# A change to a kernel

A Trainium2 kernel in raw Bass. Each change is traced through the code before it is run; then its result is given, and at the end why.

## The inputs

From the reference program:

~~~python
kernel_name = 'mk_adaln_d1_jaxref_r8_69dcf3'
~~~

The reference program's inputs, by name, type and shape:

~~~text
L0_attn_x: float32 [8, 512, 128]
L0_attn_Wq: float32 [128, 128]
L0_attn_Wk: float32 [128, 128]
L0_attn_Wv: float32 [128, 128]
L0_attn_Wo: float32 [128, 128]
L0_attn_Wg1: float32 [128, 8]
L0_attn_Wg2: float32 [8, 128]
L0_attn_ln_w: float32 [128]
L0_attn_ln_b: float32 [128]
L0_ffn_ln1_w: float32 [128]
L0_ffn_ln1_b: float32 [128]
L0_ffn_w_qkv: float32 [128, 384]
L0_ffn_w_proj: float32 [128, 128]
L0_ffn_ln2_w: float32 [128]
L0_ffn_ln2_b: float32 [128]
L0_ffn_gate_w: float32 [128, 8]
L0_ffn_gate_b: float32 [8]
L0_ffn_w1: float32 [8, 128, 512]
L0_ffn_w2: float32 [8, 512, 128]
L0_c: float32 [8, 128]
L0_wmod: float32 [128, 768]
~~~

## The kernel

This version passes the check below. Parts that the changes do not touch are left out, as marked.

~~~python
from contextlib import ExitStack
import numpy as np
import concourse.bass as bass
from concourse import mybir
F32 = mybir.dt.float32
F32R = mybir.dt.float32r
ALU = mybir.AluOpType
ACT = mybir.ActivationFunctionType
AX = mybir.AxisListType.X
P = 128
HEADS = 16
HD = P // HEADS
E = 8
LN_X, LN_ATTN, LN_X1, LN_H, LN_X2 = range(5)
LNS = 5
STEPS = 73
EPS = 1e-5
HG = 4
HJ = HEADS // HG
QR = 32
TABLE = {}
_at = 0
for _name, _n in (("ident", P), ("causal", P), ("blockdiag", P), ("head_mask", HEADS), ("cos", 4 * HD),
                  ("sin", 4 * HD), ("k_sel", 3), ("q_sel", 3), ("quad_mask", HJ), ("rank", E)):
    TABLE[_name] = (_at, _n)
    _at += _n
TABLE_COLS = _at
def constants(tokens):
    t = np.zeros((P, TABLE_COLS), np.float32)
    def put(name, values):
        a, n = TABLE[name]
        t[:, a:a + n] = np.asarray(values, np.float32).reshape(P, n)
# ... lines 33 to 45 left out
    put("q_sel", np.stack([np.choose(block, [1, -1, 1, 0]), np.choose(block, [0, 1, 0, 0]), 0 * p], -1))
    put("quad_mask", p[:, None] // QR == np.arange(HJ)[None, :])
    put("rank", np.broadcast_to(np.arange(E) - E, (P, E)))
    return t
def build(nc, a, out, scratch):
    B, S, D = a["x"].shape
    NT = S // P
    HID = a["w1"].shape[2]
    HT = HID // P
    NQ = HG * HJ * NT
    SCALE = float(1.0 / np.sqrt(HD))
    assert D == P and S == 512 and HT == 4 and NT == 4
    with ExitStack() as ctx:
        def sb(name, shape, dt=F32):
            return ctx.enter_context(nc.sbuf_tensor(name, shape, dt))
        def sem(name):
            return ctx.enter_context(nc.semaphore(name))
        table = sb("table", [P, TABLE_COLS])
        def const(name):
            s, n = TABLE[name]
            return table[:, s:s + n]
        ident = const("ident")
# ... lines 68 to 73 left out
        proj_w = sb("proj_w", [P, P])
        router_w = sb("router_w", [P, E])
        router_b = sb("router_b", [P, E])
        w1 = sb("w1", [P, E, HID])
        w2 = sb("w2", [P, E, HT, P])
        ln_cols = sb("ln_cols", [P, 6])
        minus_half = sb("minus_half", [P, NT])
        cT = sb("cT", [P, B])
        cth = sb("cth", [P, B])
        mod = sb("mod", [B, 6 * P])
# ... lines 84 to 90 left out
        norm = sb("norm", [P, NT, P])
        h = sb("h", [P, NT, P])
        hT = sb("hT", [P, S])
# ... lines 94 to 97 left out
        qT = sb("qT", [P, S])
        kT = sb("kT", [P, S])
        exps = sb("exps", [P, 3, HJ, 2, S])
        last_slot = exps[:, 2].rearrange("p b c d -> p (b c d)")
        scores_m = last_slot[:, 0:16 * P].rearrange("p (a h n) -> p a h n", a=2, h=8)
        tanh_qk, silu_qk = (last_slot[:, a:a + 2 * P * NT].rearrange("p (t n) -> p t n", t=NT)
                            for a in (16 * P, 16 * P + 2 * P * NT))
        acc = last_slot[:, 0:NT * P].rearrange("p (t n) -> p t n", t=NT)
        q_blocks = exps[:, :, :, :, :].rearrange("p a b c d -> p (a b c d)")[:, 0:NT * HEADS * P]\
            .rearrange("p (c h n) -> p c h n", c=NT, h=HEADS)
        state = sb("state", [P, 3, P])
        x1 = sb("x1", [P, NT, P])
        vones = sb("vones", [P, NT, HEADS, QR])
# ... lines 111 to 117 left out
        yT = sb("yT", [P, HG, S])
        recip = sb("recip", [P, NT, HEADS])
        logits = sb("logits", [P, NT, E])
        best = sb("best", [P, NT])
        onehot = sb("onehot", [P, NT, E])
        gelu = exps[:, 0:2].rearrange("p a b c d -> p a (b c d)")[:, :, 0:HT * S]\
            .rearrange("p a (t n) -> p a t n", t=HT)
        y_out = sb("y_out", [P, NT, P])
        bank = ctx.enter_context(nc.psum_tensor("bank", [P, 8, S], F32))
        loaded = sem("loaded")
        prepared = sem("prepared")
        silu_c = sem("silu_c")
        mod_mm = sem("mod_mm")
        mod_step = sem("mod_step")
        mod_ready = sem("mod_ready")
        mod_stored = sem("mod_stored")
        x_landed = sem("x_landed")
        mod_landed = sem("mod_landed")
        dve_step = sem("dve_step")
# ... lines 137 to 162 left out
        x1_ready = sem("x1_ready")
# ... lines 164 to 179 left out
        y_transposed = sem("y_transposed")
        y_ready = sem("y_ready")
        logits_mm = sem("logits_mm")
        up_mm = sem("up_mm")
        gelu_ready = sem("gelu_ready")
        down_mm = sem("down_mm")
        picked = sem("picked")
        y_final = sem("y_final")
        stored = sem("stored")
        N_FIRST, N_LOADS = 16, 17
        U = NQ // 2
        LAG_S2 = 16 + 8
        LAG_PV = 12
        block = ctx.enter_context(nc.Block())
        @block.sync
        def _(sp):
            def load(dst, src):
                sp.dma_start(dst, src).then_inc(loaded, 16)
            load(table[:, :], a["table"])
            load(cT[:, :], a["cT"])
            load(w1[:, 0:2, :].rearrange("p e n -> p (e n)")[:, 0:6 * P], a["wmod"])
            for n, name in enumerate(("Wq", "Wk", "Wv")):
                load(attn_w[:, n * P:(n + 1) * P], a[name])
            load(gate1_w[:, :], a["Wg1"])
            load(gate2_w[:, :], a["Wg2"])
            load(attn_wo[:, :], a["Wo"])
            load(msa_w[:, :], a["w_qkv"])
            load(proj_w[:, :], a["w_proj"])
            load(router_w[:, :], a["gate_w"])
            load(router_b[:, :], a["gate_b"].unsqueeze(0).broadcast_to([P, E]))
            load(ln_cols[:, :], a["ln_cols"])
            load(w1[:, 2:E, :], a["w1"][2:E].rearrange("e p n -> p e n"))
            load(w2[:, :, :, :], a["w2"].rearrange("e (t p) n -> p e t n", p=P))
            sp.wait_ge(mod_mm, 1)
            load(w1[:, 0:2, :], a["w1"][0:2].rearrange("e p n -> p e n"))
            sp.wait_ge(mod_ready, 1)
            sp.dma_start(scratch, mod[:, :]).then_inc(mod_stored, 16)
            sp.wait_ge(mod_stored, 16)
            with sp.Fori(0, B) as i:
                sp.wait_ge(x1_ready, i)
                sp.dma_start(x[:, :, :], a["x"][bass.ds(i, 1)].rearrange("a (t p) d -> p (a t) d", p=P))\
                    .then_inc(x_landed, 16)
                sp.wait_ge(y_final, i)
                sp.dma_start(mod_bc[:, :, :], scratch[bass.ds(i, 1)].rearrange("a (m d) -> a m d", d=P)
                             .broadcast_to([P, 6, P])).then_inc(mod_landed, 16)
                for g in range(HG):
                    sp.wait_ge(shiftT_ready, i * HG + g + 1)
                    for j in range(HJ):
                        r = QR * j + 3 * HD
                        sp.dma_start(q_quads[r:r + 2, g, j, :].bitcast(F32), shiftT[2 * j:2 * j + 2, g, :].bitcast(F32))\
                            .then_inc(shift_landed, 16)
                sp.wait_ge(y_final, i + 1)
                sp.dma_start(out[bass.ds(i, 1)].rearrange("a (t p) d -> p (a t) d", p=P), y_out[:, :, :])\
                    .then_inc(stored, 16)
            sp.wait_ge(stored, 16 * B)
        @block.gpsimd
        def _(pool):
            nc.gpsimd.memset(minus_half[:, :], -0.5).then_inc(prepared, 1)
            pool.wait_ge(loaded, 16 * N_LOADS)
            with pool.Fori(0, B) as i:
                def rsqrt(n):
                    pool.wait_ge(var_ready, i * LNS + n + 1)
                    nc.gpsimd.tensor_tensor(rstd[:, :], vareps[:, :], minus_half[:, :], ALU.pow)\
                        .then_inc(rstd_ready, 1)
                def modulate(n, scale, bias):
                    pool.wait_ge(norm_ready, i * LNS + (LN_X, LN_X1)[n] + 1)
                    nc.gpsimd.tensor_tensor(h[:, :, :], norm[:, :, :],
                                            mod_bc[:, scale, :].unsqueeze(1).broadcast_to([P, NT, P]), ALU.mult)\
                        .then_inc(pool_step, 1)
                    pool.wait_ge(pool_step, i * 2 + n + 1)
                    nc.gpsimd.tensor_tensor(h[:, :, :], h[:, :, :],
                                            mod_bc[:, bias, :].unsqueeze(1).broadcast_to([P, NT, P]), ALU.add)\
                        .then_inc(h_ready, 1)
                rsqrt(LN_X)
                modulate(0, 1, 0)
                pool.wait_ge(qT_ready, i + 1)
                for c in range(NT):
                    nc.gpsimd.tensor_tensor(q_blocks[:, c], qT[:, c * P:(c + 1) * P].unsqueeze(1)
                                            .broadcast_to([P, HEADS, P]),
                                            const("head_mask").unsqueeze(2).broadcast_to([P, HEADS, P]), ALU.mult)\
                        .then_inc(blocks_ready, 1)
                rsqrt(LN_ATTN)
                rsqrt(LN_X1)
                modulate(1, 4, 3)
                rsqrt(LN_H)
                for g in range(HG):
                    pool.wait_ge(parts_ready, i * 2 * HG + 2 * g + 2)
                    nc.gpsimd.tensor_tensor(q_quads[:, g], kq_parts[:, 2 * g + 1, :].bitcast(F32).unsqueeze(1)
                                            .broadcast_to([P, HJ, S]),
                                            const("quad_mask").unsqueeze(2).broadcast_to([P, HJ, S]), ALU.mult)\
                        .then_inc(quads_ready, 1)
                rsqrt(LN_X2)
        @block.scalar
        def _(act):
            act.wait_ge(loaded, 16 * N_FIRST)
            nc.scalar.activation(cth[:, :], cT[:, :], ACT.Tanh, scale=0.5).then_inc(silu_c, 1)
            with act.Fori(0, B) as i:
                def copy_T(n, w, b):
                    act.wait_ge(transposed, i * 5 + n + 1)
                    nc.scalar.activation(hT[:, :], bank[:, 7, :], ACT.Identity, scale=w, bias=b)\
                        .then_inc(hT_ready, 1)
                copy_T(0, 1.0, 0.0)
                act.wait_ge(qkv_mm, i + 1)
                nc.scalar.activation(tanh_qk[:, :, :], bank[:, 2:6, 0:2 * P], ACT.Tanh, scale=0.5)\
                    .then_inc(tanh_ready, 1)
                act.wait_ge(gate_mm, i + 1)
                nc.scalar.activation(tanh_gate[:, :, :].rearrange("p t n -> p (t n)"), bank[:, 7, :], ACT.Tanh,
                                     scale=0.5).then_inc(gate_ready, 1)
                act.wait_ge(qk_transposed, i + 1)
                nc.scalar.activation(qT[:, :], bank[:, 0, :], ACT.Identity).then_inc(qT_ready, 1)
                nc.scalar.activation(kT[:, :], bank[:, 1, :], ACT.Identity).then_inc(kT_ready, 1)
                copy_T(1, ln_cols[:, 0:1], ln_cols[:, 1:2])
                copy_T(2, ln_cols[:, 2:3], ln_cols[:, 3:4])
                for r in range(2 * HG):
                    act.wait_ge(qkproj_mm, i * 2 * HG + r + 1)
                    if r >= 2:
                        act.wait_ge(parts_ready, i * 2 * HG + r - 1)
                    s = const(("k_sel", "q_sel")[r % 2])
                    nc.scalar.activation(rounded[:, r % 2, :], bank[:, 2 + r % 4, :], ACT.Identity,
                                         scale=s[:, 0:1], bias=s[:, 2:3]).then_inc(rounded_ready, 1)
                def copy_y(g):
                    act.wait_ge(pv_mm, i * 2 * HG + 2 * g + 2)
                    nc.scalar.activation(yT[:, g, :], bank[:, 6, :], ACT.Identity).then_inc(yT_ready, 1)
                for u in range(U):
                    grp, j = u // HJ, u % HJ
                    act.wait_ge(s2_mm, i * U + u + 1)
                    if j == 0 and grp >= 3:
                        act.wait_ge(pv_mm, i * 2 * HG + grp - 2)
                    nc.scalar.activation(exps[:, grp % 3, j], bank[:, 2 + 2 * (u % 2):4 + 2 * (u % 2), :],
                                         ACT.Exp, scale=SCALE).then_inc(exp_ready, 1)
                    if u >= 12 and u % 8 == 4:
                        copy_y((u - 12) // 8)
                copy_y(HG - 1)
                copy_T(3, 1.0, 0.0)
                copy_T(4, ln_cols[:, 4:5], ln_cols[:, 5:6])
                for r in range(E * HT):
                    e, t = divmod(r, HT)
                    act.wait_ge(up_mm, i * E * HT + r + 1)
                    if t == 0 and e >= 2:
                        act.wait_ge(down_mm, i * E + e - 1)
                    nc.scalar.activation(gelu[:, e % 2, t, :], bank[:, 2 + r % 4, :], ACT.Gelu_apprx_tanh)\
                        .then_inc(gelu_ready, 1)
        @block.tensor
        def _(pe):
            mm = nc.tensor.matmul
            pe.wait_ge(silu_c, 2)
            wmod = w1[:, 0:2, :].rearrange("p e n -> p (e n)")
            mm(bank[0:B, 0, :], cth[:, :], wmod[:, 0:S], start=True, stop=True)
            mm(bank[0:B, 1, 0:2 * P], cth[:, :], wmod[:, S:6 * P], start=True, stop=True).then_inc(mod_mm, 1)
            pe.wait_ge(loaded, 16 * N_LOADS)
            pe.wait_ge(prepared, 12)
            with pe.Fori(0, B) as i:
                def tile(T, t):
                    return T[:, t * P:(t + 1) * P]
                def transpose_tiles(b, src, signal):
                    for t in range(NT):
                        last = nc.tensor.transpose(tile(bank[:, b, :], t), src(t), ident)
                    if signal is not None:
                        last.then_inc(signal, 1)
# ... lines 339 to 343 left out
                last.then_inc(qkv_mm, 1)
                mm(bank[0:HD, 6, :], gate1_w[:, :], hT[:, :], start=True, stop=True).then_inc(g1_mm, 1)
                pe.wait_ge(g1_ready, i + 1)
                for t in range(NT):
# ... lines 348 to 406 left out
                def k_part(g):
                    return kq_parts[:, 2 * g, :]
                def max_scores(a):
                    g, j, t = a // (HJ * NT), a // NT % HJ, a % NT
                    if j == t == 0:
                        pe.wait_ge(quads_ready, i * HG + g + 1)
                    if a >= 2:
                        pe.wait_ge(max_taken, i * NQ + a - 1)
                    mm(bank[:, a % 2, :], tile(q_quads[:, g, j], t), k_part(g), start=True, stop=True)\
                        .then_inc(max_mm, 1)
                def shift_rows(g):
                    pe.wait_ge(shift_ready, i * HG + g + 1)
                    if g >= 1:
                        pe.wait_ge(shiftT_ready, i * HG + g)
                    for t in range(NT):
                        last = mm(tile(bank[0:2 * HJ, 7, :], t), shift[:, g, t].rearrange("p j s -> p (j s)"),
                                  ident, start=True, stop=True)
                    last.then_inc(shift_mm, 1)
                def shifted_scores(m):
                    u, n = divmod(m, 2)
                    g, half, j = u // 8, u // 4 % 2, u % 4
                    if m % 16 == 0:
                        pe.wait_ge(shift_landed, i * 16 * HG * HJ + 16 * HJ * (g + 1))
                    if u >= 2 and n == 0:
                        pe.wait_ge(exp_ready, i * U + u - 1)
                    last = mm(bank[:, 2 + 2 * (u % 2) + n, :], tile(k_part(g), 2 * half + n), q_quads[:, g, j],
                              start=True, stop=True)
                    if n == 1:
                        last.then_inc(s2_mm, 1)
# ... lines 436 to 471 left out
                for t in range(NT):
                    last = mm(bank[:, 1, t * E:(t + 1) * E], tile(hT, t), router_w[:, :], start=True, stop=True)
                last.then_inc(logits_mm, 1)
                def up(e):
                    for t in range(HT):
                        r = e * HT + t
                        if r >= 4:
                            pe.wait_ge(gelu_ready, i * E * HT + r - 3)
                        mm(bank[:, 2 + r % 4, :], w1[:, e, t * P:(t + 1) * P], hT[:, :], start=True, stop=True)\
                            .then_inc(up_mm, 1)
                def down(e):
                    pe.wait_ge(gelu_ready, i * E * HT + (e + 1) * HT)
                    if e >= 2:
                        pe.wait_ge(picked, i * E + e - 1)
                    for t in range(NT):
                        for n in range(HT):
                            last = mm(tile(bank[:, 6 + e % 2, :], t), tile(gelu[:, e % 2, n], t), w2[:, e, n, :],
                                      start=n == 0, stop=n == HT - 1)
                    last.then_inc(down_mm, 1)
                up(0)
                for e in range(E):
                    if e + 1 < E:
                        up(e + 1)
                    down(e)
        @block.vector
        def _(dve):
            V = nc.vector
            dve.wait_ge(silu_c, 1)
            V.scalar_tensor_tensor(cth[:, :], cth[:, :], 1.0, cT[:, :], ALU.add, ALU.mult).then_inc(silu_c, 1)
            V.memset(rep_w[:, :, :, :, :, :].rearrange("p a b c d e -> p (a b c d e)"), 0.0).then_inc(prepared, 1)
            V.memset(vones[:, :, :, :].rearrange("p a b c -> p (a b c)"), 0.0).then_inc(prepared, 1)
            dve.wait_ge(prepared, 3)
            V.memset(vones[:, :, :, HD:HD + 1].rearrange("p a b c -> p (a b c)"), 1.0).then_inc(prepared, 1)
            for part in range(2):
                for g in range(HG):
                    src = msa_w[:, part * P + g * QR:part * P + (g + 1) * QR].rearrange("p (j d) -> p j d", d=HD)
                    V.tensor_copy(rep_w[:, part, g, :, 0:3, :], src.unsqueeze(2).broadcast_to([P, HJ, 3, HD]))\
                        .then_inc(prepared, 1)
            dve.wait_ge(mod_mm, 1)
            V.tensor_scalar(mod[:, 0:S], bank[0:B, 0, :], 0.5, None, ALU.mult).then_inc(mod_step, 1)
            V.tensor_scalar(mod[:, S:6 * P], bank[0:B, 1, 0:2 * P], 0.5, None, ALU.mult).then_inc(mod_step, 1)
            dve.wait_ge(mod_step, 2)
            for n, m in enumerate((1, 4)):
                V.tensor_scalar(mod[:, m * P:(m + 1) * P], mod[:, m * P:(m + 1) * P], 1.0, None, ALU.add)\
                    .then_inc(mod_step, 1)
            for n, m in enumerate((2, 5)):
                V.tensor_scalar(modt[:, m * P:(m + 1) * P], mod[:, m * P:(m + 1) * P], 0.0, 2.0, ALU.is_ge,
                                ALU.mult).then_inc(mod_step, 1)
            for n, m in enumerate((2, 5)):
                gate = mod[:, m * P:(m + 1) * P]
                dve.wait_ge(mod_step, 6 + 3 * n)
                V.scalar_tensor_tensor(gate, gate, -1.0, gate, ALU.mult, ALU.max).then_inc(mod_step, 1)
                dve.wait_ge(mod_step, 7 + 3 * n)
                V.tensor_scalar(gate, gate, 0.25, None, ALU.max).then_inc(mod_step, 1)
                dve.wait_ge(mod_step, 8 + 3 * n)
                V.scalar_tensor_tensor(gate, modt[:, m * P:(m + 1) * P], -1.0, gate, ALU.add, ALU.mult)\
                    .then_inc(mod_step, 1)
            dve.wait_ge(mod_step, 12)
            V.engine_nop().then_inc(mod_ready, 1)
            dve.wait_ge(prepared, 12)
            with dve.Fori(0, B) as i:
                steps = [0]
                def step(instruction):
                    steps[0] += 1
                    instruction.then_inc(dve_step, 1)
                def settle():
                    dve.wait_ge(dve_step, i * STEPS + steps[0])
                def layer_norm(n, src, eps):
                    for t in range(NT):
                        step(V.bn_stats(stats[:, t, :], src[:, t, :]))
                    settle()
                    (mean_e, var_e), (mean_o, var_o) = ((stats[:, :, n], stats[:, :, n + 1]) for n in (1, 4))
                    mean, diff, var = (moments[:, n, :] for n in range(3))
                    step(V.tensor_tensor(mean, mean_e, mean_o, ALU.add))
                    step(V.tensor_tensor(diff, mean_e, mean_o, ALU.subtract))
                    step(V.tensor_tensor(var, var_e, var_o, ALU.add))
                    settle()
                    step(V.tensor_scalar(mean, mean, 0.5, None, ALU.mult))
                    step(V.tensor_tensor(diff, diff, diff, ALU.mult))
                    step(V.tensor_scalar(var, var, 1.0 / P, eps, ALU.mult, ALU.add))
                    settle()
                    V.scalar_tensor_tensor(vareps[:, :], diff, 0.25, var, ALU.mult, ALU.add).then_inc(var_ready, 1)
                    dve.wait_ge(rstd_ready, i * LNS + n + 1)
                    for t in range(NT):
                        last = V.tensor_scalar(norm[:, t, :], src[:, t, :], mean[:, t:t + 1], rstd[:, t:t + 1],
                                               ALU.subtract, ALU.mult)
                    last.then_inc(norm_ready, 1)
# ... lines 559 to 580 left out
                def add_state(c):
                    dve.wait_ge(state_mm, i * (NT - 1) + c + 1)
                    masked = V.tensor_tensor(state[:, c, :], bank[:, 6, 0:P], const("blockdiag"), ALU.mult)
                    if c == 0:
                        masked.then_inc(state_ready, 1)
                    else:
                        step(masked)
                        settle()
                        V.tensor_tensor(state[:, c, :], state[:, c, :], state[:, c - 1, :], ALU.add)\
                            .then_inc(state_ready, 1)
                def gate_chunk(c):
                    dve.wait_ge(attn_mm, i * 2 * NT + 2 * c + 2)
                    V.scalar_tensor_tensor(h[:, c, :], tanh_gate[:, c, :], 1.0, bank[:, c % 2, 0:P],
                                           ALU.add, ALU.mult).then_inc(gated, 1)
# ... lines 595 to 609 left out
                layer_norm(LN_ATTN, h, 4 * EPS)
                def scaled(n, dst, src, m, plus):
                    step(V.tensor_tensor(dst[:, :, :], src, mod_bc[:, m, :].unsqueeze(1).broadcast_to([P, NT, P]),
                                         ALU.mult))
                    settle()
                    return V.tensor_tensor(dst[:, :, :], dst[:, :, :], plus[:, :, :], ALU.add)
                def tiles(b):
                    return bank[:, b, :].rearrange("p (t n) -> p t n", n=P)
                dve.wait_ge(out_mm, i * 2 + 1)
                scaled(0, x1, tiles(0), 2, x).then_inc(x1_ready, 1)
                dve.wait_ge(x1_ready, i + 1)
                layer_norm(LN_X1, x1, EPS)
                dve.wait_ge(h_ready, i * 2 + 2)
                layer_norm(LN_H, h, EPS)
# ... lines 624 to 632 left out
                def split_maxima(g):
                    dve.wait_ge(max_taken, i * NQ + 16 * (g + 1))
                    step(V.tensor_copy(negmax_hi[:, g], negmax[:, g]))
                    settle()
                    hi = negmax_hi[:, g].bitcast(F32).rearrange("p j t -> p t j")
                    step(V.tensor_copy(shift[:, g, :, :, 0], hi))
                    V.tensor_tensor(shift[:, g, :, :, 1], negmax[:, g].rearrange("p j t -> p t j"), hi,
                                    ALU.subtract).then_inc(shift_ready, 1)
                def copy_shift(g):
                    dve.wait_ge(shift_mm, i * HG + g + 1)
                    V.tensor_copy(shiftT[:, g, :], bank[0:2 * HJ, 7, :]).then_inc(shiftT_ready, 1)
                for a in range(NQ):
                    g, j, t = a // (HJ * NT), a // NT % HJ, a % NT
# ... lines 646 to 660 left out
                dve.wait_ge(out_mm, i * 2 + 2)
                V.tensor_tensor(h[:, :, :], tiles(0), h[:, :, :], ALU.add).then_inc(x2_ready, 1)
                dve.wait_ge(x2_ready, i + 1)
                layer_norm(LN_X2, h, EPS)
# ... lines 665 to 675 left out
                settle()
                step(V.tensor_reduce(best[:, :], onehot[:, :, :], AX, ALU.min))
                settle()
                step(V.tensor_tensor(onehot[:, :, :], rank_bc, best_bc, ALU.is_equal))
                settle()
                for e in range(E):
                    dve.wait_ge(down_mm, i * E + e + 1)
                    for t in range(NT):
                        last = V.scalar_tensor_tensor(acc[:, t, :], tiles(6 + e % 2)[:, t, :], onehot[:, t, e:e + 1],
                                                      (h if e == 0 else acc)[:, t, :], ALU.mult, ALU.add)
                    last.then_inc(picked, 1)
                    dve.wait_ge(picked, i * E + e + 1)
                dve.wait_ge(stored, 16 * i)
                scaled(1, y_out, acc[:, :, :], 5, x1).then_inc(y_final, 1)
                assert steps[0] == STEPS, steps
def kernel(**inputs):
    import concourse.bacc as bacc
    from concourse.bass_utils import run_bass_kernel_spmd
    g = {k: np.ascontiguousarray(v) for k, v in inputs.items()}
    x = g["L0_attn_x"]
    arrays = {"x": x, "table": constants(x.shape[1]), "cT": np.ascontiguousarray(g["L0_c"].T), "wmod": g["L0_wmod"],
              "ln_cols": np.ascontiguousarray(np.stack([g[k] for k in (
                  "L0_attn_ln_w", "L0_attn_ln_b", "L0_ffn_ln1_w", "L0_ffn_ln1_b", "L0_ffn_ln2_w",
                  "L0_ffn_ln2_b")], axis=1))}
    for k in ("Wq", "Wk", "Wv", "Wo", "Wg1", "Wg2"):
        arrays[k] = g["L0_attn_" + k]
    for k in ("w_qkv", "w_proj", "gate_w", "gate_b", "w1", "w2"):
        arrays[k] = g["L0_ffn_" + k]
    nc = bacc.Bacc("TRN2", target_bir_lowering=False, num_devices=1)
    aps = {k: nc.dram_tensor("in_" + k, v.shape, F32, kind="ExternalInput").ap() for k, v in arrays.items()}
    out = nc.dram_tensor("out_0", x.shape, F32, kind="ExternalOutput").ap()
    scratch = nc.dram_tensor("modulation", (x.shape[0], 6 * P), F32).ap()
    build(nc, aps, out, scratch)
    r = run_bass_kernel_spmd(nc, [{"in_" + k: v for k, v in arrays.items()}], core_ids=[0])
    return r.results[0]["out_0"]
~~~

## The check

Each version is built for the chip and then run in the instruction-level simulator with its race detector on. The run must end, and the outputs must be finite and agree with the reference within bounds. A version can fail by a data race, a semaphore race, a deadlock, NaN or inf, wrong values, a read of memory that it has not written, or a refusal by the build. The simulator fills memory that was never written with NaN and refuses most reads of bytes that still belong to an earlier tile.

## Change 1, to the kernel above

~~~diff
--- before.py
+++ after.py
@@ -4,6 +4,7 @@
 from concourse import mybir
 F32 = mybir.dt.float32
 F32R = mybir.dt.float32r
+U32 = mybir.dt.uint32
 ALU = mybir.AluOpType
 ACT = mybir.ActivationFunctionType
 AX = mybir.AxisListType.X
@@ -13,15 +14,19 @@
 E = 8
 LN_X, LN_ATTN, LN_X1, LN_H, LN_X2 = range(5)
 LNS = 5
-STEPS = 73
+STEPS = 74
 EPS = 1e-5
 HG = 4
 HJ = HEADS // HG
 QR = 32
+TILES = 32
+SLOT_TILES = TILES + E
+RING = 4
 TABLE = {}
 _at = 0
 for _name, _n in (("ident", P), ("causal", P), ("blockdiag", P), ("head_mask", HEADS), ("cos", 4 * HD),
-                  ("sin", 4 * HD), ("k_sel", 3), ("q_sel", 3), ("quad_mask", HJ), ("rank", E)):
+                  ("sin", 4 * HD), ("k_sel", 3), ("q_sel", 3), ("quad_mask", HJ), ("rank", E), ("ones", P),
+                  ("tile_starts", TILES), ("slot_tiles", SLOT_TILES), ("before", E * E), ("upto", E * E)):
     TABLE[_name] = (_at, _n)
     _at += _n
 TABLE_COLS = _at
@@ -46,15 +51,21 @@
     put("q_sel", np.stack([np.choose(block, [1, -1, 1, 0]), np.choose(block, [0, 1, 0, 0]), 0 * p], -1))
     put("quad_mask", p[:, None] // QR == np.arange(HJ)[None, :])
     put("rank", np.broadcast_to(np.arange(E) - E, (P, E)))
+    put("ones", np.ones((P, P)))
+    put("tile_starts", np.broadcast_to(P * np.arange(TILES), (P, TILES)))
+    put("slot_tiles", np.broadcast_to(np.arange(SLOT_TILES), (P, SLOT_TILES)))
+    e = np.arange(E)
+    put("before", np.broadcast_to((e[None, :] < e[:, None]).reshape(-1), (P, E * E)))
+    put("upto", np.broadcast_to((e[None, :] <= e[:, None]).reshape(-1), (P, E * E)))
     return t
-def build(nc, a, out, scratch):
+def build(nc, a, out, scratch, residual, z_slots, y_slots):
     B, S, D = a["x"].shape
     NT = S // P
     HID = a["w1"].shape[2]
     HT = HID // P
     NQ = HG * HJ * NT
     SCALE = float(1.0 / np.sqrt(HD))
-    assert D == P and S == 512 and HT == 4 and NT == 4
+    assert D == P and S == 512 and HT == 4 and NT == 4 and B * NT == TILES and SLOT_TILES % RING == 0
     with ExitStack() as ctx:
         def sb(name, shape, dt=F32):
             return ctx.enter_context(nc.sbuf_tensor(name, shape, dt))
@@ -74,8 +85,6 @@
         proj_w = sb("proj_w", [P, P])
         router_w = sb("router_w", [P, E])
         router_b = sb("router_b", [P, E])
-        w1 = sb("w1", [P, E, HID])
-        w2 = sb("w2", [P, E, HT, P])
         ln_cols = sb("ln_cols", [P, 6])
         minus_half = sb("minus_half", [P, NT])
         cT = sb("cT", [P, B])
@@ -98,11 +107,15 @@
         qT = sb("qT", [P, S])
         kT = sb("kT", [P, S])
         exps = sb("exps", [P, 3, HJ, 2, S])
+        wide = exps[:, :, :, :, :].rearrange("p a b c d -> p (a b c d)")
+        wmod = wide[:, 0:6 * P]
+        w1 = wide[:, 0:E * HID].rearrange("p (e n) -> p e n", e=E)
+        w2 = wide[:, E * HID:2 * E * HID].rearrange("p (e t n) -> p e t n", e=E, t=HT)
+        residual_in = wide[:, 2 * E * HID:2 * E * HID + TILES * P].rearrange("p (t n) -> p t n", n=P)
         last_slot = exps[:, 2].rearrange("p b c d -> p (b c d)")
         scores_m = last_slot[:, 0:16 * P].rearrange("p (a h n) -> p a h n", a=2, h=8)
         tanh_qk, silu_qk = (last_slot[:, a:a + 2 * P * NT].rearrange("p (t n) -> p t n", t=NT)
                             for a in (16 * P, 16 * P + 2 * P * NT))
-        acc = last_slot[:, 0:NT * P].rearrange("p (t n) -> p t n", t=NT)
         q_blocks = exps[:, :, :, :, :].rearrange("p a b c d -> p (a b c d)")[:, 0:NT * HEADS * P]\
             .rearrange("p (c h n) -> p c h n", c=NT, h=HEADS)
         state = sb("state", [P, 3, P])
@@ -120,9 +133,31 @@
         logits = sb("logits", [P, NT, E])
         best = sb("best", [P, NT])
         onehot = sb("onehot", [P, NT, E])
-        gelu = exps[:, 0:2].rearrange("p a b c d -> p a (b c d)")[:, :, 0:HT * S]\
-            .rearrange("p a (t n) -> p a t n", t=HT)
         y_out = sb("y_out", [P, NT, P])
+        onehots = sb("onehots", [P, TILES, E])
+        z_all = sb("z_all", [P, TILES, P])
+        y_all = z_all
+        totals = sb("totals", [P, 2, TILES, E])
+        counts = sb("counts", [P, E])
+        over = sb("over", [P, E, TILES])
+        tiles_of = sb("tiles_of", [P, E])
+        square = sb("square", [P, E, E])
+        starts = sb("starts", [P, E])
+        ends = sb("ends", [P, E])
+        place = sb("place", [P, TILES, E])
+        slot_f = sb("slot_f", [P, TILES])
+        slot = sb("slot", [P, TILES], U32)
+        past = sb("past", [P, SLOT_TILES, E])
+        expert_f = sb("expert_f", [P, SLOT_TILES])
+        expert = sb("expert", [P, SLOT_TILES], U32)
+        zeros = sb("zeros", [P, P])
+        z_in = sb("z_in", [P, RING, P])
+        zT = sb("zT", [P, 2, P])
+        gelu = yT[:, 0:2]
+        geluT = yT[:, 2:4]
+        y_tile = sb("y_tile", [P, RING, P])
+        gate_b_rows = vones[:, :, :, :].rearrange("p a b c -> p (a b c)")[:, 0:B * P]\
+            .rearrange("p (b n) -> p b n", b=B)
         bank = ctx.enter_context(nc.psum_tensor("bank", [P, 8, S], F32))
         loaded = sem("loaded")
         prepared = sem("prepared")
@@ -130,7 +165,6 @@
         mod_mm = sem("mod_mm")
         mod_step = sem("mod_step")
         mod_ready = sem("mod_ready")
-        mod_stored = sem("mod_stored")
         x_landed = sem("x_landed")
         mod_landed = sem("mod_landed")
         dve_step = sem("dve_step")
@@ -180,13 +214,31 @@
         y_transposed = sem("y_transposed")
         y_ready = sem("y_ready")
         logits_mm = sem("logits_mm")
+        kept = sem("kept")
+        stored = sem("stored")
+        zeroed = sem("zeroed")
+        counted = sem("counted")
+        route_step = sem("route_step")
+        slots_ready = sem("slots_ready")
+        experts_ready = sem("experts_ready")
+        scattered = sem("scattered")
+        w_loaded = sem("w_loaded")
+        residual_landed = sem("residual_landed")
+        z_landed = sem("z_landed")
+        z_mm = sem("z_mm")
+        zT_done = sem("zT_done")
         up_mm = sem("up_mm")
-        gelu_ready = sem("gelu_ready")
+        gelu_done = sem("gelu_done")
+        gelu_mm = sem("gelu_mm")
+        geluT_done = sem("geluT_done")
         down_mm = sem("down_mm")
-        picked = sem("picked")
-        y_final = sem("y_final")
-        stored = sem("stored")
-        N_FIRST, N_LOADS = 16, 17
+        y_done = sem("y_done")
+        y_stored = sem("y_stored")
+        gathered = sem("gathered")
+        final_step = sem("final_step")
+        row_done = sem("row_done")
+        out_stored = sem("out_stored")
+        N_LOADS = 14
         U = NQ // 2
         LAG_S2 = 16 + 8
         LAG_PV = 12
@@ -197,7 +249,7 @@
                 sp.dma_start(dst, src).then_inc(loaded, 16)
             load(table[:, :], a["table"])
             load(cT[:, :], a["cT"])
-            load(w1[:, 0:2, :].rearrange("p e n -> p (e n)")[:, 0:6 * P], a["wmod"])
+            load(wmod, a["wmod"])
             for n, name in enumerate(("Wq", "Wk", "Wv")):
                 load(attn_w[:, n * P:(n + 1) * P], a[name])
             load(gate1_w[:, :], a["Wg1"])
@@ -208,18 +260,14 @@
             load(router_w[:, :], a["gate_w"])
             load(router_b[:, :], a["gate_b"].unsqueeze(0).broadcast_to([P, E]))
             load(ln_cols[:, :], a["ln_cols"])
-            load(w1[:, 2:E, :], a["w1"][2:E].rearrange("e p n -> p e n"))
-            load(w2[:, :, :, :], a["w2"].rearrange("e (t p) n -> p e t n", p=P))
-            sp.wait_ge(mod_mm, 1)
-            load(w1[:, 0:2, :], a["w1"][0:2].rearrange("e p n -> p e n"))
             sp.wait_ge(mod_ready, 1)
-            sp.dma_start(scratch, mod[:, :]).then_inc(mod_stored, 16)
-            sp.wait_ge(mod_stored, 16)
+            sp.dma_start(scratch, mod[:, :]).then_inc(stored, 16)
+            sp.wait_ge(stored, 16)
             with sp.Fori(0, B) as i:
-                sp.wait_ge(x1_ready, i)
+                sp.wait_ge(x1_ready, i + 1)
                 sp.dma_start(x[:, :, :], a["x"][bass.ds(i, 1)].rearrange("a (t p) d -> p (a t) d", p=P))\
                     .then_inc(x_landed, 16)
-                sp.wait_ge(y_final, i)
+                sp.wait_ge(kept, i + 1)
                 sp.dma_start(mod_bc[:, :, :], scratch[bass.ds(i, 1)].rearrange("a (m d) -> a m d", d=P)
                              .broadcast_to([P, 6, P])).then_inc(mod_landed, 16)
                 for g in range(HG):
@@ -228,13 +276,40 @@
                         r = QR * j + 3 * HD
                         sp.dma_start(q_quads[r:r + 2, g, j, :].bitcast(F32), shiftT[2 * j:2 * j + 2, g, :].bitcast(F32))\
                             .then_inc(shift_landed, 16)
-                sp.wait_ge(y_final, i + 1)
-                sp.dma_start(out[bass.ds(i, 1)].rearrange("a (t p) d -> p (a t) d", p=P), y_out[:, :, :])\
+                sp.wait_ge(kept, i + 2)
+                sp.dma_start(residual[bass.ds(i, 1)].rearrange("a (t p) d -> p (a t) d", p=P), y_out[:, :, :])\
                     .then_inc(stored, 16)
-            sp.wait_ge(stored, 16 * B)
+            sp.wait_ge(kept, B + 1)
+            sp.dma_start(w1, a["w1"].rearrange("e p n -> p e n")).then_inc(w_loaded, 16)
+            sp.dma_start(w2, a["w2"].rearrange("e (t p) n -> p e t n", p=P)).then_inc(w_loaded, 16)
+            sp.wait_ge(stored, 16 * (B + 1))
+            sp.dma_start(residual_in, residual.rearrange("b (t p) d -> p (b t) d", p=P)).then_inc(residual_landed, 16)
+            sp.dma_start(gate_b_rows, scratch[:, 5 * P:6 * P].unsqueeze(0).broadcast_to([P, B, P]))\
+                .then_inc(residual_landed, 16)
+            sp.wait_ge(scattered, 16 * TILES)
+            def load_z(n, ring):
+                sp.dma_start(z_in[:, ring, :], z_slots[bass.ds(n * P, P), :]).then_inc(z_landed, 16)
+            def store_y(n, ring):
+                sp.wait_ge(y_done, n + 1)
+                sp.dma_start(y_slots[bass.ds(n * P, P), :], y_tile[:, ring, :]).then_inc(y_stored, 16)
+            for n in range(RING):
+                load_z(n, n)
+            with sp.Fori(1, SLOT_TILES // RING) as k:
+                for r in range(RING):
+                    sp.wait_ge(z_mm, (k - 1) * RING + r + 1)
+                    load_z(k * RING + r, r)
+                    store_y((k - 1) * RING + r, r)
+            for n in range(SLOT_TILES - RING, SLOT_TILES):
+                store_y(n, n % RING)
+            for b in range(B):
+                sp.wait_ge(row_done, b + 1)
+                sp.dma_start(out[b].rearrange("(t p) d -> p t d", p=P), y_all[:, b * NT:(b + 1) * NT, :])\
+                    .then_inc(out_stored, 16)
+            sp.wait_ge(out_stored, 16 * B)
         @block.gpsimd
         def _(pool):
             nc.gpsimd.memset(minus_half[:, :], -0.5).then_inc(prepared, 1)
+            nc.gpsimd.memset(zeros[:, :], 0.0).then_inc(zeroed, 1)
             pool.wait_ge(loaded, 16 * N_LOADS)
             with pool.Fori(0, B) as i:
                 def rsqrt(n):
@@ -269,9 +344,22 @@
                                             const("quad_mask").unsqueeze(2).broadcast_to([P, HJ, S]), ALU.mult)\
                         .then_inc(quads_ready, 1)
                 rsqrt(LN_X2)
+            pool.wait_ge(slots_ready, 1)
+            pool.wait_ge(zeroed, 17)
+            for t in range(TILES):
+                pool.indirect_dma_start(z_slots, bass.IndirectOffsetOnAxis(ap=slot[:, t:t + 1], axis=0),
+                                        z_all[:, t, :], None).then_inc(scattered, 16)
+            pool.wait_ge(y_stored, 16 * SLOT_TILES)
+            for t in range(TILES):
+                pool.indirect_dma_start(y_all[:, t, :], None, y_slots,
+                                        bass.IndirectOffsetOnAxis(ap=slot[:, t:t + 1], axis=0))\
+                    .then_inc(gathered, 16)
         @block.scalar
         def _(act):
-            act.wait_ge(loaded, 16 * N_FIRST)
+            act.wait_ge(zeroed, 1)
+            act.dma_start(z_slots.rearrange("(t p) d -> p t d", p=P),
+                          zeros[:, :].unsqueeze(1).broadcast_to([P, SLOT_TILES, P])).then_inc(zeroed, 16)
+            act.wait_ge(loaded, 16 * N_LOADS)
             nc.scalar.activation(cth[:, :], cT[:, :], ACT.Tanh, scale=0.5).then_inc(silu_c, 1)
             with act.Fori(0, B) as i:
                 def copy_T(n, w, b):
@@ -312,18 +400,30 @@
                 copy_y(HG - 1)
                 copy_T(3, 1.0, 0.0)
                 copy_T(4, ln_cols[:, 4:5], ln_cols[:, 5:6])
-                for r in range(E * HT):
-                    e, t = divmod(r, HT)
-                    act.wait_ge(up_mm, i * E * HT + r + 1)
-                    if t == 0 and e >= 2:
-                        act.wait_ge(down_mm, i * E + e - 1)
-                    nc.scalar.activation(gelu[:, e % 2, t, :], bank[:, 2 + r % 4, :], ACT.Gelu_apprx_tanh)\
-                        .then_inc(gelu_ready, 1)
+            def copy_z(n, r):
+                act.wait_ge(z_mm, n + 1)
+                nc.scalar.activation(zT[:, r % 2, :], bank[:, r % 2, 0:P], ACT.Identity, scale=ln_cols[:, 4:5],
+                                     bias=ln_cols[:, 5:6]).then_inc(zT_done, 1)
+            def activate(n, r):
+                act.wait_ge(up_mm, n + 1)
+                nc.scalar.activation(gelu[:, r % 2], bank[:, 2 + r % 2, :], ACT.Gelu_apprx_tanh)\
+                    .then_inc(gelu_done, 1)
+            copy_z(0, 0)
+            for n in range(RING):
+                copy_z(n + 1, n + 1)
+                activate(n, n)
+            with act.Fori(1, SLOT_TILES // RING - 1) as k:
+                for r in range(RING):
+                    copy_z(k * RING + r + 1, r + 1)
+                    activate(k * RING + r, r)
+            for n in range(SLOT_TILES - RING, SLOT_TILES):
+                if n + 1 < SLOT_TILES:
+                    copy_z(n + 1, n + 1)
+                activate(n, n)
         @block.tensor
         def _(pe):
             mm = nc.tensor.matmul
             pe.wait_ge(silu_c, 2)
-            wmod = w1[:, 0:2, :].rearrange("p e n -> p (e n)")
             mm(bank[0:B, 0, :], cth[:, :], wmod[:, 0:S], start=True, stop=True)
             mm(bank[0:B, 1, 0:2 * P], cth[:, :], wmod[:, S:6 * P], start=True, stop=True).then_inc(mod_mm, 1)
             pe.wait_ge(loaded, 16 * N_LOADS)
@@ -472,27 +572,62 @@
                 for t in range(NT):
                     last = mm(bank[:, 1, t * E:(t + 1) * E], tile(hT, t), router_w[:, :], start=True, stop=True)
                 last.then_inc(logits_mm, 1)
-                def up(e):
-                    for t in range(HT):
-                        r = e * HT + t
-                        if r >= 4:
-                            pe.wait_ge(gelu_ready, i * E * HT + r - 3)
-                        mm(bank[:, 2 + r % 4, :], w1[:, e, t * P:(t + 1) * P], hT[:, :], start=True, stop=True)\
-                            .then_inc(up_mm, 1)
-                def down(e):
-                    pe.wait_ge(gelu_ready, i * E * HT + (e + 1) * HT)
-                    if e >= 2:
-                        pe.wait_ge(picked, i * E + e - 1)
-                    for t in range(NT):
-                        for n in range(HT):
-                            last = mm(tile(bank[:, 6 + e % 2, :], t), tile(gelu[:, e % 2, n], t), w2[:, e, n, :],
-                                      start=n == 0, stop=n == HT - 1)
-                    last.then_inc(down_mm, 1)
-                up(0)
-                for e in range(E):
-                    if e + 1 < E:
-                        up(e + 1)
-                    down(e)
+            pe.wait_ge(kept, B + 1)
+            flat = onehots[:, :, :].rearrange("p t e -> p (t e)")
+            mm(bank[:, 0, 0:TILES * E], const("causal"), flat, start=True, stop=True)
+            mm(bank[:, 1, 0:TILES * E], const("ones"), flat, start=True, stop=True).then_inc(counted, 1)
+            def transpose_z(n, r):
+                pe.wait_ge(z_landed, 16 * (n + 1))
+                nc.tensor.transpose(bank[:, r % 2, 0:P], z_in[:, r % RING, :], ident).then_inc(z_mm, 1)
+            def expert_of(n):
+                return pe.value_load(expert[0:1, bass.ds(n, 1)], min_val=0, max_val=E - 1)
+            def up(n, r, first):
+                e = expert_of(n)
+                pe.wait_ge(zT_done, n + 1)
+                if not first:
+                    pe.wait_ge(gelu_done, n - 1)
+                mm(bank[:, 2 + r % 2, :], zT[:, r % 2, :], w1[:, bass.ds(e, 1), :]
+                   .rearrange("p a n -> p (a n)"), start=True, stop=True).then_inc(up_mm, 1)
+            def transpose_gelu(n, r):
+                pe.wait_ge(gelu_done, n + 1)
+                for t in range(HT):
+                    last = nc.tensor.transpose(bank[:, 4 + r % 2, t * P:(t + 1) * P],
+                                               gelu[:, r % 2, t * P:(t + 1) * P], ident)
+                last.then_inc(gelu_mm, 1)
+            def down(n, r, first):
+                e = expert_of(n)
+                pe.wait_ge(geluT_done, n + 1)
+                if not first:
+                    pe.wait_ge(y_done, n - 1)
+                for t in range(HT):
+                    last = mm(bank[:, 6 + r % 2, 0:P], geluT[:, r % 2, t * P:(t + 1) * P],
+                              w2[:, bass.ds(e, 1), t, :].rearrange("p a n -> p (a n)"),
+                              start=t == 0, stop=t == HT - 1)
+                last.then_inc(down_mm, 1)
+            pe.wait_ge(experts_ready, 1)
+            pe.wait_ge(w_loaded, 32)
+            transpose_z(0, 0)
+            for n in range(RING):
+                transpose_z(n + 1, n + 1)
+                up(n, n, n < 2)
+                if n >= 1:
+                    transpose_gelu(n - 1, n - 1)
+                if n >= 2:
+                    down(n - 2, n - 2, n < 4)
+            with pe.Fori(1, SLOT_TILES // RING - 1) as k:
+                for r in range(RING):
+                    transpose_z(k * RING + r + 1, r + 1)
+                    up(k * RING + r, r, False)
+                    transpose_gelu(k * RING + r - 1, r - 1)
+                    down(k * RING + r - 2, r - 2, False)
+            for n in range(SLOT_TILES - RING, SLOT_TILES + 2):
+                if n + 1 < SLOT_TILES:
+                    transpose_z(n + 1, n + 1)
+                if n < SLOT_TILES:
+                    up(n, n, False)
+                if n - 1 < SLOT_TILES:
+                    transpose_gelu(n - 1, n - 1)
+                down(n - 2, n - 2, False)
         @block.vector
         def _(dve):
             V = nc.vector
@@ -527,7 +662,9 @@
                 V.scalar_tensor_tensor(gate, modt[:, m * P:(m + 1) * P], -1.0, gate, ALU.add, ALU.mult)\
                     .then_inc(mod_step, 1)
             dve.wait_ge(mod_step, 12)
-            V.engine_nop().then_inc(mod_ready, 1)
+            V.memset(y_out[:, 0, 0:1], 0.0).then_inc(x1_ready, 1)
+            V.memset(y_out[:, 0, 1:2], 0.0).then_inc(kept, 1)
+            V.memset(y_out[:, 0, 2:3], 0.0).then_inc(mod_ready, 1)
             dve.wait_ge(prepared, 12)
             with dve.Fori(0, B) as i:
                 steps = [0]
@@ -617,7 +754,7 @@
                     return bank[:, b, :].rearrange("p (t n) -> p t n", n=P)
                 dve.wait_ge(out_mm, i * 2 + 1)
                 scaled(0, x1, tiles(0), 2, x).then_inc(x1_ready, 1)
-                dve.wait_ge(x1_ready, i + 1)
+                dve.wait_ge(x1_ready, i + 2)
                 layer_norm(LN_X1, x1, EPS)
                 dve.wait_ge(h_ready, i * 2 + 2)
                 layer_norm(LN_H, h, EPS)
@@ -676,18 +813,78 @@
                 settle()
                 step(V.tensor_reduce(best[:, :], onehot[:, :, :], AX, ALU.min))
                 settle()
-                step(V.tensor_tensor(onehot[:, :, :], rank_bc, best_bc, ALU.is_equal))
+                step(V.tensor_tensor(onehots[:, bass.ds(i * NT, NT), :], rank_bc, best_bc, ALU.is_equal))
+                step(V.tensor_copy(z_all[:, bass.ds(i * NT, NT), :], norm[:, :, :]))
+                dve.wait_ge(stored, 16 * i + 16)
+                scaled(1, y_out, h[:, :, :], 5, x1).then_inc(kept, 1)
                 settle()
-                for e in range(E):
-                    dve.wait_ge(down_mm, i * E + e + 1)
-                    for t in range(NT):
-                        last = V.scalar_tensor_tensor(acc[:, t, :], tiles(6 + e % 2)[:, t, :], onehot[:, t, e:e + 1],
-                                                      (h if e == 0 else acc)[:, t, :], ALU.mult, ALU.add)
-                    last.then_inc(picked, 1)
-                    dve.wait_ge(picked, i * E + e + 1)
-                dve.wait_ge(stored, 16 * i)
-                scaled(1, y_out, acc[:, :, :], 5, x1).then_inc(y_final, 1)
+                dve.wait_ge(kept, i + 2)
                 assert steps[0] == STEPS, steps
+            count = [0]
+            def route(instruction):
+                count[0] += 1
+                instruction.then_inc(route_step, 1)
+                dve.wait_ge(route_step, count[0])
+            def by_tile(b):
+                return bank[:, b, 0:TILES * E].rearrange("p (t e) -> p t e", e=E)
+            dve.wait_ge(counted, 1)
+            route(V.tensor_copy(totals[:, 0], by_tile(1)))
+            src, ahead = 0, 1
+            while ahead < TILES:
+                V.tensor_copy(totals[:, 1 - src, 0:ahead], totals[:, src, 0:ahead])\
+                    .then_inc(route_step, 1)
+                count[0] += 1
+                route(V.tensor_tensor(totals[:, 1 - src, ahead:TILES], totals[:, src, ahead:TILES],
+                                      totals[:, src, 0:TILES - ahead], ALU.add))
+                src, ahead = 1 - src, 2 * ahead
+            inclusive = totals[:, src]
+            route(V.tensor_tensor(over[:, :, :], inclusive[:, TILES - 1, :].unsqueeze(2).broadcast_to([P, E, TILES]),
+                                  const("tile_starts").unsqueeze(1).broadcast_to([P, E, TILES]), ALU.is_gt))
+            route(V.tensor_reduce(tiles_of[:, :], over[:, :, :], AX, ALU.add))
+            for name, sums in (("before", starts), ("upto", ends)):
+                route(V.tensor_tensor(square[:, :, :], tiles_of[:, :].unsqueeze(1).broadcast_to([P, E, E]),
+                                      const(name).rearrange("p (a b) -> p a b", b=E), ALU.mult))
+                route(V.tensor_reduce(sums[:, :], square[:, :, :], AX, ALU.add))
+            route(V.tensor_tensor(past[:, :, :], const("slot_tiles").unsqueeze(2).broadcast_to([P, SLOT_TILES, E]),
+                                  ends[:, :].unsqueeze(1).broadcast_to([P, SLOT_TILES, E]), ALU.is_ge))
+            route(V.tensor_reduce(expert_f[:, :], past[:, :, :], AX, ALU.add))
+            V.tensor_scalar(expert[:, :], expert_f[:, :], float(E - 1), None, ALU.min).then_inc(experts_ready, 1)
+            route(V.tensor_scalar(starts[:, :], starts[:, :], float(P), -1.0, ALU.mult, ALU.add))
+            route(V.tensor_tensor(place[:, :, :], by_tile(0), inclusive, ALU.add))
+            route(V.tensor_tensor(place[:, :, :], place[:, :, :], by_tile(1), ALU.subtract))
+            route(V.tensor_tensor(place[:, :, :], place[:, :, :],
+                                  starts[:, :].unsqueeze(1).broadcast_to([P, TILES, E]), ALU.add))
+            route(V.tensor_tensor(place[:, :, :], place[:, :, :], onehots[:, :, :], ALU.mult))
+            route(V.tensor_reduce(slot_f[:, :], place[:, :, :], AX, ALU.add))
+            V.tensor_scalar(slot[:, :], slot_f[:, :], 0.0, float(SLOT_TILES * P - 1), ALU.max, ALU.min)\
+                .then_inc(slots_ready, 1)
+            def copy_geluT(n, r):
+                dve.wait_ge(gelu_mm, n + 1)
+                V.tensor_copy(geluT[:, r % 2], bank[:, 4 + r % 2, :]).then_inc(geluT_done, 1)
+            def copy_y(n, r, first):
+                dve.wait_ge(down_mm, n + 1)
+                if not first:
+                    dve.wait_ge(y_stored, 16 * (n + 1 - RING))
+                V.tensor_copy(y_tile[:, r % RING, :], bank[:, 6 + r % 2, 0:P]).then_inc(y_done, 1)
+            for n in range(2 * RING):
+                copy_geluT(n, n)
+                if n >= 1:
+                    copy_y(n - 1, n - 1, n <= RING)
+            with dve.Fori(2, SLOT_TILES // RING) as k:
+                for r in range(RING):
+                    copy_geluT(k * RING + r, r)
+                    copy_y(k * RING + r - 1, r - 1, False)
+            copy_y(SLOT_TILES - 1, SLOT_TILES - 1, False)
+            dve.wait_ge(residual_landed, 32)
+            for b in range(B):
+                rows = slice(b * NT, (b + 1) * NT)
+                dve.wait_ge(gathered, 16 * NT * (b + 1))
+                V.tensor_tensor(y_all[:, rows, :], y_all[:, rows, :],
+                                gate_b_rows[:, b, :].unsqueeze(1).broadcast_to([P, NT, P]), ALU.mult)\
+                    .then_inc(final_step, 1)
+                dve.wait_ge(final_step, b + 1)
+                V.tensor_tensor(y_all[:, rows, :], y_all[:, rows, :], residual_in[:, rows, :], ALU.add)\
+                    .then_inc(row_done, 1)
 def kernel(**inputs):
     import concourse.bacc as bacc
     from concourse.bass_utils import run_bass_kernel_spmd
@@ -705,6 +902,8 @@
     aps = {k: nc.dram_tensor("in_" + k, v.shape, F32, kind="ExternalInput").ap() for k, v in arrays.items()}
     out = nc.dram_tensor("out_0", x.shape, F32, kind="ExternalOutput").ap()
     scratch = nc.dram_tensor("modulation", (x.shape[0], 6 * P), F32).ap()
-    build(nc, aps, out, scratch)
+    residual = nc.dram_tensor("residual", x.shape, F32).ap()
+    z_slots, y_slots = (nc.dram_tensor(n, (SLOT_TILES * P, P), F32).ap() for n in ("z_slots", "y_slots"))
+    build(nc, aps, out, scratch, residual, z_slots, y_slots)
     r = run_bass_kernel_spmd(nc, [{"in_" + k: v for k, v in arrays.items()}], core_ids=[0])
     return r.results[0]["out_0"]
~~~

### Trace

1. Hunks in order.
- Header: `U32`, `STEPS` 73→74, `TILES=32`, `SLOT_TILES=40`, `RING=4`, and five new table columns groups.
- `build`: new DRAM `residual`, `z_slots`, `y_slots`. `w1`, `w2`, `wmod` and `residual_in` become views of `exps`, and `acc` and the old `gelu` go.
- New SBUF: `onehots`, `z_all`=`y_all`, routing tiles, `z_in`, `zT`, `y_tile`. `gelu`/`geluT` alias `yT`, and `gate_b_rows` aliases `vones`.
- Semaphores: `picked`, `y_final`, `gelu_ready`, `mod_stored` leave; about twenty arrive. `N_LOADS`=14.
- SP: late weight loads, a ring of z loads and y stores, final stores. Pool: 32 scatters, 32 gathers. ACT: zeroing DMA, ring of `copy_z`/`activate`.
- PE: expert loop leaves the batch loop; a dynamic-expert ring over banks 0 to 7 arrives. DVE: primed counters, routing, ring copies, final combine.

2. Space. `w1`+`w2` free 32 KiB. Added: `z_all` 16 KiB, `totals` 2, `z_in` 2, `y_tile` 2, `past` 1.25, `onehots`, `over`, `place`, `zT` 1 each, table 328×4 B = 1.3, `zeros` 0.5 and small ones. That is under 32 KiB, so the total shrinks. `exps` holds 3·4·2·512 = 12288 floats; the views use 4096+4096+4096, an exact fit. `gate_b_rows` needs 1024 of the 2048 floats of `vones` with B = 8.

3. Loads. table, cT, wmod, three weights, Wg1, Wg2, Wo, w_qkv, w_proj, gate_w, gate_b, ln_cols: 14, equal to `N_LOADS`. All waits on `loaded` use that full total.

4. Primed counters. `x1_ready` and `kept` start at 1 by the two memsets. At i=0 SP needs `x1_ready`≥1 and `kept`≥1; at i=7 `kept`≥8, which is batch 6 done. The store needs `kept`≥i+2, DVE needs `stored`≥16·i+16, and scratch plus i stores give exactly that. STEPS: one added step, the `z_all` copy, gives 74.

5. Does removing the expert loop free a bank too early? PE runs on to the next batch, whose first transposes need the next normalised input, behind DVE's reading of the logits. `logits_mm` itself followed `hT_ready`, so bank 7 has been read. `norm` is read by the copy after DVE waited for logits (the wait is in left-out lines), and `settle()` closes the copy before the next layer norm.

6. Are the `exps` views clobbered? `wmod` is read by the two first matmuls. `q_blocks` is written only after `qT_ready`, behind later PE work, and MATMULs complete in program order. The late `w1`/`w2` loads follow `kept`≥9, behind every attention read of batch 7.

7. Routing. Bank 0 takes the causal prefix, bank 1 the totals (256 floats each). The scan steps ahead=1,2,4,8,16, five rounds, each followed by a wait for both instructions. `tiles_of` is ceil(count/128); at most 39 tiles are used of 40. `before[a,b]` is b<a, summed over b: starts. With an inclusive `causal` (its lines are left out) place = rank − 1 + 128·start, at most 5119. Each vector instruction has at most one PSUM input.

8. `experts_ready` fires before DVE reads `by_tile(0)` and `by_tile(1)`. Can PE overwrite banks 0 and 1? `transpose_z(0, 0)` also waits `z_landed`, those loads wait `scattered`≥512, and Pool's scatters wait `slots_ready`, the last routing instruction. The bank reads are finished.

9. `z_slots`. Zeroing on ACT follows `zeroed`≥1 and Pool waits 17 before scattering. That semaphore is 1 when its DMA first uses it, while the Trainium skill's DMA rules ask for 0 at first DMA use; the value 17 can still only mean memset plus the full DMA. Padding rows are zero, so all 40 tiles are finite. The 32 scatters write distinct rows if step 7 holds. Their wait is the full 512.

10. PE/ACT/DVE ring. At n=4 PE does transpose 5, up 4, transpose_gelu 3, down 2. Up(4) into bank 2 waits `gelu_done`≥3, activation 2 done. Transpose 5 into bank 1 follows up(3), which waited `zT_done`≥4. `zT` slot n%2 is rewritten by `copy_z(n+2)` after `activate(n)` had `up_mm`. `geluT` slot: `copy_geluT(n)` follows `copy_y(n-2)`, so down(n-2) is done. Bank 6/7: down(n) waits `y_done`≥n−1. Negative r, −1 and −2, give parity 1 and 0, correct.

11. Trip counts. PE and ACT loops cover n=4..35, epilogues 36..39 (PE to 41 for the tail); DVE covers 0..7, then 8..39, then y 39. SP at n+4 loaded before storing y(n); down(n) needs transposes only to n+3. No cycle of waits.

12. Who meets the ring's DMA waits? SP issues `load_z` 0,1,2,3 at once, each `.then_inc(z_landed, 16)`, with no wait between. PE waits `z_landed`≥16 for tile 0. Up to four loads are pending on one semaphore, and an HWDGE DMA on k engines raises it piecemeal. The Trainium skill (DMA, on the increment of 16) states that two DMAs in flight sharing a semaphore let a later one's increments fill an earlier one's wait, and that completion is not FIFO per issuing engine. Nothing else orders load 0 before `nc.tensor.transpose(..., z_in[:, 0, :])`. In the middle, n=20, `z_landed`≥336 with load 21 possibly pending is the same.

13. Same question for `y_stored`. DVE `copy_y(4)` waits 16·1 while stores 0 to 3 may be pending, then overwrites `y_tile[:, 0]`. Increments of store 1 can meet it while store 0 still reads.

14. Same for `gathered`. Pool issues 32 gathers back to back; DVE waits 64·(b+1). At b=0 the value 64 can come from any mixture of 32 gathers. Only b=7, 512, is exact. By contrast `w_loaded` 32, `residual_landed` 32, `scattered` 512 and Pool's `y_stored` 640 are full totals.

15. Final combine: y·gate5 + (h·gate5 + x1) equals the old (h+y)·gate5 + x1; `y_all` is overwritten by gathers only after the scatters, through `y_stored`≥640. The values are right if order holds.

16. Weighing. Arithmetic, space, trip counts and bank reuse close. What stays open is partial waits on semaphores shared by pending DMAs: `z_landed` first, then `y_stored`, then `gathered`. The first is met when PE waits for tile 0 and is a wait that different increments can meet. The doubt is whether the detector takes DMAs of one queue as ordered; the skill gives no such order. The forecast is a semaphore race at `z_landed`.

Verdict before the run: it fails with a semaphore race (chance of passing: 42 in 100).

### Result

The version failed with a semaphore race.

~~~text
SemaphoreRace: PE (I-1626) waits for semaphore $165 z_landed >= 16, which can be met by SP (I-131) (incremented it to 16) and also by SP (I-134) (incremented it to 64): on hardware the wait may pass after either.
~~~

## Trying a fix

Step 12 found this fault: SP I-131 and I-134 are `load_z` 0 and 3, and PE I-1626 is tile 0's wait for 16 on the shared `z_landed`. Steps 13 and 14 name the same slip in `y_stored` and `gathered`; each ring slot and each batch row needs its own semaphore.

~~~diff
--- before.py
+++ after.py
@@ -225,5 +225,5 @@
         w_loaded = sem("w_loaded")
         residual_landed = sem("residual_landed")
-        z_landed = sem("z_landed")
+        z_landed = [sem(f"z_landed{r}") for r in range(RING)]
         z_mm = sem("z_mm")
         zT_done = sem("zT_done")
@@ -234,6 +234,6 @@
         down_mm = sem("down_mm")
         y_done = sem("y_done")
-        y_stored = sem("y_stored")
-        gathered = sem("gathered")
+        y_stored = [sem(f"y_stored{r}") for r in range(RING)]
+        gathered = [sem(f"gathered{b}") for b in range(B)]
         final_step = sem("final_step")
         row_done = sem("row_done")
@@ -289,8 +289,8 @@
             sp.wait_ge(scattered, 16 * TILES)
             def load_z(n, ring):
-                sp.dma_start(z_in[:, ring, :], z_slots[bass.ds(n * P, P), :]).then_inc(z_landed, 16)
+                sp.dma_start(z_in[:, ring, :], z_slots[bass.ds(n * P, P), :]).then_inc(z_landed[ring], 16)
             def store_y(n, ring):
                 sp.wait_ge(y_done, n + 1)
-                sp.dma_start(y_slots[bass.ds(n * P, P), :], y_tile[:, ring, :]).then_inc(y_stored, 16)
+                sp.dma_start(y_slots[bass.ds(n * P, P), :], y_tile[:, ring, :]).then_inc(y_stored[ring], 16)
             for n in range(RING):
                 load_z(n, n)
@@ -350,9 +350,10 @@
                 pool.indirect_dma_start(z_slots, bass.IndirectOffsetOnAxis(ap=slot[:, t:t + 1], axis=0),
                                         z_all[:, t, :], None).then_inc(scattered, 16)
-            pool.wait_ge(y_stored, 16 * SLOT_TILES)
+            for r in range(RING):
+                pool.wait_ge(y_stored[r], 16 * (SLOT_TILES // RING))
             for t in range(TILES):
                 pool.indirect_dma_start(y_all[:, t, :], None, y_slots,
                                         bass.IndirectOffsetOnAxis(ap=slot[:, t:t + 1], axis=0))\
-                    .then_inc(gathered, 16)
+                    .then_inc(gathered[t // NT], 16)
         @block.scalar
         def _(act):
@@ -577,6 +578,6 @@
             mm(bank[:, 0, 0:TILES * E], const("causal"), flat, start=True, stop=True)
             mm(bank[:, 1, 0:TILES * E], const("ones"), flat, start=True, stop=True).then_inc(counted, 1)
-            def transpose_z(n, r):
-                pe.wait_ge(z_landed, 16 * (n + 1))
+            def transpose_z(n, r, k=0):
+                pe.wait_ge(z_landed[r % RING], 16 * (k + r // RING + 1))
                 nc.tensor.transpose(bank[:, r % 2, 0:P], z_in[:, r % RING, :], ident).then_inc(z_mm, 1)
             def expert_of(n):
@@ -617,5 +618,5 @@
             with pe.Fori(1, SLOT_TILES // RING - 1) as k:
                 for r in range(RING):
-                    transpose_z(k * RING + r + 1, r + 1)
+                    transpose_z(k * RING + r + 1, r + 1, k)
                     up(k * RING + r, r, False)
                     transpose_gelu(k * RING + r - 1, r - 1)
@@ -862,8 +863,8 @@
                 dve.wait_ge(gelu_mm, n + 1)
                 V.tensor_copy(geluT[:, r % 2], bank[:, 4 + r % 2, :]).then_inc(geluT_done, 1)
-            def copy_y(n, r, first):
+            def copy_y(n, r, first, k=0):
                 dve.wait_ge(down_mm, n + 1)
                 if not first:
-                    dve.wait_ge(y_stored, 16 * (n + 1 - RING))
+                    dve.wait_ge(y_stored[r % RING], 16 * (k + r // RING))
                 V.tensor_copy(y_tile[:, r % RING, :], bank[:, 6 + r % 2, 0:P]).then_inc(y_done, 1)
             for n in range(2 * RING):
@@ -874,10 +875,10 @@
                 for r in range(RING):
                     copy_geluT(k * RING + r, r)
-                    copy_y(k * RING + r - 1, r - 1, False)
+                    copy_y(k * RING + r - 1, r - 1, False, k)
             copy_y(SLOT_TILES - 1, SLOT_TILES - 1, False)
             dve.wait_ge(residual_landed, 32)
             for b in range(B):
                 rows = slice(b * NT, (b + 1) * NT)
-                dve.wait_ge(gathered, 16 * NT * (b + 1))
+                dve.wait_ge(gathered[b], 16 * NT)
                 V.tensor_tensor(y_all[:, rows, :], y_all[:, rows, :],
                                 gate_b_rows[:, b, :].unsqueeze(1).broadcast_to([P, NT, P]), ALU.mult)\
~~~

A slot's next load follows `z_mm`, and its next store follows `y_done`, so each later increment is ordered after the wait that does not count it. Pool waits 160 on each store semaphore and DVE 64 on each row, both full totals. The r = -1 and r = 4 cases give counts k - 1 and k + 1 through floor division. Thirteen more semaphores should fit in 256. The main remaining risk is an unseen fault in the routing or the final combine. Chance of passing: 77 in 100.

The patched version passed the check.

The run confirms that the patched version passes; the patched version was not run on a chip. The patch cures the fault and gives up no overlap. No run tested the `y_stored` or `gathered` hunks alone. "each batch row needs its own semaphore" is too strong: a wait for all 512 on one `gathered` would also do. For r = 4, "counts k - 1 and k + 1" is off: the wait is for 16·(k + 2).

## Why change 1 failed

The deciding rule comes from the Trainium skill on DMA: when two DMAs in flight share a semaphore, a wait that counts only the earlier one can be met by increments of the later one, because completion is not FIFO per issuing engine. Before the change the experts read weights and activations already in SBUF, so there was no ring of DMAs here to wait for.

A chip could be harmed too: the skill reports stale partitions from this pattern in one test program on trn2.

The trace in hindsight. The forecast was right, and step 12 decided it. Steps 13 and 14 named two further faults, `copy_y(4)` waiting 16 on `y_stored` and the batch waits 64·(b+1) on `gathered`. The failing run reported neither, and the patched version has neither. Step 16's doubt, whether the detector orders DMAs of one queue, is settled for the completions of these loads: it does not take them as ordered. The patched version keeps `zeroed` starting at 1, so step 9's remark did not stop the check; its effect on a chip is not known. Step 5 rested partly on left-out lines around `logits_mm`, and step 7 assumed the contents of `causal`.

To carry over. When a change adds a ring of DMA loads or stores, compare each wait with the total of all increments that may be pending on that semaphore. A partial count needs one semaphore per in-flight slot, or per group that is awaited whole, unless each increment that it leaves out is ordered after the wait or after the increments that it counts.
